# A change to a kernel

A Trainium2 kernel in raw Bass. Each change is traced through the code before it is run; then its result is given, and at the end why.

## The inputs

The reference program's inputs, by name, type and shape:

~~~text
L0_attn_hidden_states: float32 [16, 256, 128]
L0_attn_Wq: float32 [128, 128]
L0_attn_bq: float32 [128]
L0_attn_Wk: float32 [128, 128]
L0_attn_bk: float32 [128]
L0_attn_Wv: float32 [128, 128]
L0_attn_bv: float32 [128]
L0_attn_W1: float32 [128, 128]
L0_attn_b1: float32 [128]
L0_attn_W2: float32 [128, 16]
L0_attn_b2: float32 [16]
L0_ffn_router_w: float32 [32, 128]
L0_ffn_router_bias: float32 [32]
L0_ffn_gate_w: float32 [32, 128, 128]
L0_ffn_up_w: float32 [32, 128, 128]
L0_ffn_down_w: float32 [32, 128, 128]
L0_ffn_sgate_w: float32 [512, 128]
L0_ffn_sup_w: float32 [512, 128]
L0_ffn_sdown_w: float32 [128, 512]
L1_attn_ln1_g: float32 [128]
L1_attn_ln1_b: float32 [128]
L1_attn_ln2_g: float32 [128]
L1_attn_ln2_b: float32 [128]
L1_attn_time_decay: float32 [128]
L1_attn_time_first: float32 [128]
L1_attn_time_mix_k: float32 [128]
L1_attn_time_mix_v: float32 [128]
L1_attn_time_mix_r: float32 [128]
L1_attn_att_Wk: float32 [128, 128]
L1_attn_att_Wv: float32 [128, 128]
L1_attn_att_Wr: float32 [128, 128]
L1_attn_att_Wo: float32 [128, 128]
L1_attn_cm_k: float32 [128]
L1_attn_cm_r: float32 [128]
L1_attn_ffn_Wk: float32 [512, 128]
L1_attn_ffn_Wr: float32 [128, 128]
L1_attn_ffn_Wv: float32 [128, 512]
L1_ffn_shared_w1: float32 [512, 128]
L1_ffn_shared_w2: float32 [128, 512]
L1_ffn_experts_w1: float32 [8, 512, 128]
L1_ffn_experts_w2: float32 [8, 128, 512]
L1_ffn_gate_w: float32 [8, 128]
~~~

## The kernel

This version passes the check below. Parts that the changes do not touch are left out, as marked.

~~~python
import itertools
from contextlib import ExitStack
import numpy as np
import concourse.bass as bass
from concourse import mybir
F32 = mybir.dt.float32
F32R = mybir.dt.float32r
BF16 = mybir.dt.bfloat16
ALU = mybir.AluOpType
ACT = mybir.ActivationFunctionType
AX = mybir.AxisListType
P = 128
NB, T = 16, 256
TILES = NB * T // P
GROUPS = 8
# ... lines 16 to 18 left out
TPB = T // P
N = TILES * P
HEADS, HD = 16, 8
# ... lines 22 to 25 left out
HQ = 4
# ... lines 27 to 30 left out
STD_EPS = 1e-6
FROM = 1
NEVER = -1e38
# ... lines 34 to 39 stand in the diff
    def mark(self, ins):
        self.n += 1
        ins.then_inc(self.sem, 1)
    def wait(self):
        self.eng.wait_ge(self.sem, FROM + self.base + self.n)
# ... lines 45 to 47 left out
def build(nc, a, out):
    top = ExitStack()
    with top:
        def keep(name, cols, dt=F32, rows=P):
            return top.enter_context(nc.sbuf_tensor(name, [rows, cols], dt))
        ready = []
        taken = []
        def ready_semaphores(n):
            engines = (nc.sync, nc.scalar, nc.vector, nc.gpsimd, nc.tensor)
            for i in range(n):
                ready.append(nc.alloc_semaphore(f"ready_{next(serial)}"))
                engines[i % len(engines)].sem_inc(ready[-1], FROM)
# ... lines 60 to 82 left out
        def row_stats(dve, src, done):
            with dve.Fori(0, GROUPS) as g:
                for t in range(TPG):
                    nc.vector.bn_stats(at(stats, g * (TPG * 6) + t * 6, 6),
                                       at(src, g * GW + t * P)).then_inc(done, 1)
            dve.wait_ge(done, FROM + TILES)
# ... lines 89 to 97 left out
        def norm_dve(dve, c, src, stats_done, var_ready, std_ready):
            row_stats(dve, src, stats_done)
            merge_stats(c, stats[:, :], mean[:, :], rstd[:, :], spread[:, :], P // 2)
            dve.sem_inc(var_ready, 1)
            dve.wait_ge(std_ready, FROM + 1)
            c.link(nc.vector.reciprocal(rstd[:, :], rstd[:, :]))
        def norm_act(act, var_ready, std_ready):
            act.wait_ge(var_ready, FROM + 1)
            nc.scalar.activation(rstd[:, :], rstd[:, :], ACT.Sqrt, bias=eps_ln[:, :],
                                 scale=1.0 / P).then_inc(std_ready, 1)
        def norm_rows(dve, src, dst, done, tiles=TPG):
            with dve.Fori(0, GROUPS) as g:
# ... lines 110 to 113 left out
                last.then_inc(done, 1)
        def transposes(pe, src, banks, ready, done, evacuated):
            for g in range(GROUPS):
# ... lines 117 to 122 left out
                last.then_inc(done, 1)
        with ExitStack() as s:
            loaded, made = semaphore("x_loaded"), semaphore("constants_made")
            with nc.Block() as block:
                @block.sync
                def _(sp):
                    sp.dma_start(x_tok[:, :].rearrange("p (b u c) -> p b u c", u=TPB, c=P),
                                 a["x"].rearrange("b (u p) c -> p b u c", p=P)).then_inc(loaded, 16)
                    sp.wait_ge(loaded, FROM + 16)
# ... lines 132 to 137 left out
                def _(pool):
                    nc.gpsimd.memset(ident[:, :], 0.0).then_inc(made, 1)
                    pool.wait_ge(made, FROM + 1)
                    nc.gpsimd.affine_select(out=ident[:, :], in_=ident[:, :], compare_op=ALU.not_equal,
                                            fill=1.0, base=0, pattern=[[-1, P]], channel_multiplier=1)
        attention0(nc, a, locals())
        add_normed(nc, locals())
        experts(nc, a, locals(), 0)
        add_normed(nc, locals())
        clear_semaphores(90)
        rwkv(nc, a, locals())
        add_normed(nc, locals())
        clear_semaphores(50)
        experts(nc, a, locals(), 1)
        add_normed(nc, locals())
        with nc.semaphore("stored") as stored, nc.Block() as block:
            @block.sync
            def _(sp):
                sp.dma_start(out.rearrange("b (u p) c -> p b u c", p=P),
                             x_tok[:, :].rearrange("p (b u c) -> p b u c", u=TPB, c=P)).then_inc(stored, 16)
                sp.wait_ge(stored, 16)
def add_normed(nc, env):
    x_tok, y_tok = env["x_tok"], env["y_tok"]
    with ExitStack() as s:
        sem = lambda n: env["semaphore"](n)
        stats_done, self_done, var_ready, std_ready, normed = map(
            sem, ("stats_done", "dve_done", "var_ready", "std_ready", "normed"))
        with nc.Block() as block:
            @block.vector
            def _(dve):
                c = Chain(dve, self_done)
                env["norm_dve"](dve, c, y_tok, stats_done, var_ready, std_ready)
                env["norm_rows"](dve, y_tok, y_tok, normed)
            @block.scalar
            def _(act):
                env["norm_act"](act, var_ready, std_ready)
            @block.gpsimd
            def _(pool):
                with pool.Fori(0, GROUPS) as g:
                    pool.wait_ge(normed, FROM + g + 1)
                    nc.gpsimd.tensor_tensor(at(x_tok, g * GW, GW), at(x_tok, g * GW, GW),
                                            at(y_tok, g * GW, GW), ALU.add)
def attention0(nc, a, env):
# ... lines 181 to 183 left out
    with phase:
        def sb(name, cols, dt=F32, rows=P):
            return phase.enter_context(nc.sbuf_tensor(name, [rows, cols], dt))
# ... lines 187 to 193 left out
        with ExitStack() as s:
            def tb(name, cols, dt=F32, rows=P):
                return s.enter_context(nc.sbuf_tensor(name, [rows, cols], dt))
# ... lines 197 to 203 left out
            b2 = tb("b2", 1, rows=PR)
            h_fm = tb("h_fm", N)
            qk_tok = tb("qk_tok", LO * 2 * P)
# ... lines 207 to 212 stand in the diff
            stats_done, self_done, var_ready, std_ready = map(
                sem, ("stats_done", "dve_done", "var_ready", "std_ready"))
            rows_ready, fm_ps, fm_sb = sem("rows_ready"), sem("fm_ps"), sem("fm_sb")
            v_ps, v_sb = sem("v_ps"), sem("v_sb")
            qk_ps, qk_sb, turned_ps, turned_sb = map(sem, ("qk_ps", "qk_sb", "turned_ps", "turned_sb"))
# ... lines 218 to 223 left out
            NTURN = 2 * HEADS // TPG
            up = {"q": ps[3], "k": ps[4]}
            down = {"q": ps[5], "k": ps[6]}
            with nc.Block() as block:
                @block.sync
                def _(sp):
                    for n in w:
                        sp.dma_start(w[n][:, :], a[n]).then_inc(weights, 16)
                    for n in b:
                        sp.dma_start(b[n][:, :], a[n]).then_inc(weights, 16)
                    for i, n in enumerate("qk"):
# ... lines 235 to 241 stand in the diff
                @block.gpsimd
# ... lines 243 to 248 stand in the diff
                    pe.wait_ge(weights, FROM + WLOADS * 16)
                    pe.wait_ge(fm_sb, FROM + GROUPS)
                    hf = h_fm[:, :].rearrange("p (b t l) -> p l b t", t=HI, l=LO)
# ... lines 252 to 294 left out
                def _(act):
                    env["norm_act"](act, var_ready, std_ready)
                    with act.Fori(0, GROUPS // 2) as g2:
                        for u in range(2):
                            act.wait_ge(fm_ps, FROM + g2 * 2 + u + 1)
                            nc.scalar.activation(at(h_fm, g2 * (2 * GW) + u * GW, GW), ps[6 + u][:, :],
                                                 ACT.Copy).then_inc(fm_sb, 1)
                    for n in range(2 * NTURN):
                        half, x, hq = n // NTURN, n % NTURN // (NTURN // 2), n % (NTURN // 2)
                        act.wait_ge(turned_ps, FROM + n + 1)
                        dst = rows_fm["qk"[x]][:, :].rearrange("p (b h t) -> p h b t", h=HEADS, t=HI)
                        nc.scalar.activation(
                            dst[:, hq * TPG:(hq + 1) * TPG, half * NB // 2:(half + 1) * NB // 2, :],
                            ps[2 + n % 2][:, :].rearrange("p (h b t) -> p h b t", h=TPG, t=HI),
                            ACT.Copy).then_inc(turned_sb, 1)
                    act.wait_ge(weights, FROM + WLOADS * 16)
                    with act.Fori(0, GROUPS) as g:
                        for x in "qk":
                            act.wait_ge(up_ps[x], FROM + g + 1)
                            act.wait_ge(pr_ps[x], FROM + g)
                            nc.scalar.activation(gelu[x][:, :], up[x][:, :], ACT.Gelu,
                                                 bias=b["b1"][:, :]).then_inc(up_sb[x], 1)
                @block.vector
                def _(dve):
# ... lines 319 to 322 left out
                    for n in range(2 * NQ):
# ... lines 324 to 327 left out
                        nc.vector.tensor_tensor(
                            qk_tok[:, :].rearrange("p (h l d) -> p l h d", l=LO, d=HD)[:, 2 * i:2 * i + 2],
                            ps[n % 2][:, :].rearrange("p (l h d) -> p l h d", l=2, d=HD),
                            b_qk[:, :].rearrange("p (h d) -> p h d", d=HD).unsqueeze(1).broadcast_to(
                                [P, 2, 2 * HEADS, HD]), ALU.add).then_inc(qk_sb, 1)
                    steps = 6 + 2 * BPG
                    with dve.Fori(0, GROUPS) as g:
# ... lines 335 to 343 left out
                        c.link(nc.vector.tensor_tensor(vmean[:, :], sv[:, :, 1], sv[:, :, 4], ALU.add))
                        c.link(nc.vector.tensor_scalar(vmean[:, :], vmean[:, :], 0.5, None, ALU.mult))
# ... lines 346 to 352 stand in the diff
                        dve.wait_ge(vt_ps, FROM + g + 1)
                        nc.vector.tensor_copy(at(v_tok, g * GW, GW), ps[7][:, :]).then_inc(vt_sb, 1)
# ... lines 355 to 365 left out
                        while c.n < steps:
                            dve.sem_inc(v_self, 1)
                            c.n += 1
                        c.wait()
        with ExitStack() as s:
            def tb(name, cols, dt=F32, rows=P):
                return s.enter_context(nc.sbuf_tensor(name, [rows, cols], dt))
            sem = lambda n: env["semaphore"](n)
            psq = [s.enter_context(nc.psum_tensor(f"ps_q{i}", [P, HQ * T], F32)) for i in range(2)]
            pso = [s.enter_context(nc.psum_tensor(f"ps_o{i}", [P, GW], F32)) for i in range(2 * TPB)]
            q_parts = tb("q_parts", N, F32R)
            pick = tb("pick", HEADS * P, F32R)
            q_tok, k_tok = tb("q_tok", TILES * HEADS), tb("k_tok", TILES * HEADS)
            k_sum = tb("k_sum", NB * HEADS)
            qn, kn = tb("qn", T), tb("kn", T)
            hi_r = tb("hi_r", T, F32R, rows=PR)
# ... lines 382 to 388 stand in the diff
            self_done, var_ready, std_ready = map(sem, ("dve_done", "var_ready", "std_ready"))
            prep, qk_rows, qk_ps, qk_sb = sem("prep"), sem("qk_rows"), sem("qk_ps"), sem("qk_sb")
            ksum_ps, ksum_sb = sem("ksum_ps"), sem("ksum_sb")
            pick_made, rows_cleared = sem("pick_made"), sem("rows_cleared")
# ... lines 393 to 400 stand in the diff
            with nc.Block() as block:
                @block.vector
                def _(dve):
# ... lines 404 to 407 left out
                    dve.sem_inc(var_ready, 1)
# ... lines 409 to 412 left out
                    with dve.Fori(0, NB) as b_:
                        c = Chain(dve, prep, b_ * steps)
                        dve.wait_ge(qk_ps, FROM + b_)
                        c.mark(nc.vector.tensor_scalar(qn[0:PR, :], at(proj["q"], b_ * T, T), at(pmean["q"], b_, 1),
                                                       at(rs, b_, 1), ALU.subtract, ALU.mult))
                        c.link(nc.vector.tensor_scalar(kn[0:PR, :], at(proj["k"], b_ * T, T), at(pmean["k"], b_, 1),
                                                       at(rs, b_, 1), ALU.subtract, ALU.mult))
                        dve.sem_inc(qk_rows, 1)
                        nc.vector.tensor_copy(q_parts[0:HR, bass.ds(b_ * T, T)], qn[0:HR, :])
                        c.link(nc.vector.tensor_copy(hi_r[HR:PR, :], qn[HR:PR, :]))
                        c.link(nc.vector.tensor_tensor(q_parts[HR:PR, bass.ds(b_ * T, T)], qn[HR:PR, :],
# ... lines 424 to 445 stand in the diff
                                last = nc.vector.tensor_reduce(
                                    sums[:, o:o + HALF * VC].rearrange("p (h r) -> p h r", r=VC),
                                    pso[u * 2 + half][:, 0:HALF * HV].rearrange("p (h s r) -> p h r s", s=PARTS, r=VC),
                                    axis=AX.X, op=ALU.add)
                        last.then_inc(sums_out, 1)
                        dve.wait_ge(sums_out, FROM + b_ + 1)
                        S = sums[:, :].rearrange("p (h r) -> p h r", r=VC)
                        q = at(q_tok, b_ * (TPB * HEADS), TPB * HEADS)
                        q_b = q.unsqueeze(2).broadcast_to([P, TPB * HEADS, HD])
# ... lines 455 to 458 left out
                        c.mark(nc.vector.tensor_tensor(n1[:, :], n1[:, :], S[:, :, 2 * HD + 1], ALU.subtract))
                        ks = at(k_sum, b_ * HEADS, HEADS).unsqueeze(1).broadcast_to([P, TPB, HEADS])
                        c.mark(nc.vector.tensor_tensor(n2[:, :].rearrange("p (u h) -> p u h", h=HEADS),
                                                       n2[:, :].rearrange("p (u h) -> p u h", h=HEADS), ks, ALU.subtract))
                        c.link(nc.vector.tensor_tensor(num3, num3, S[:, :, HD:2 * HD], ALU.subtract))
                        c.link(nc.vector.scalar_tensor_tensor(n1[:, :], n1[:, :], 2.0, n2[:, :], ALU.mult, ALU.subtract))
                        c.link(nc.vector.tensor_scalar(n1[:, :], n1[:, :], 1e-4, None, ALU.max))
                        c.link(nc.vector.reciprocal(n1[:, :], n1[:, :]))
                        c.link(nc.vector.tensor_scalar(n1[:, :], n1[:, :], 2.0, None, ALU.mult))
# ... lines 468 to 473 stand in the diff
                    nc.scalar.activation(pvar["q"][:, :], pvar["q"][:, :], ACT.Sqrt, bias=eps_std[0:PR, :],
                                         scale=0.5 / T).then_inc(std_ready, 1)
                    with act.Fori(0, NB) as b_:
                        act.wait_ge(qk_ps, FROM + b_ + 1)
                        for x, dst in enumerate((q_tok, k_tok)):
                            last = nc.scalar.activation(
                                at(dst, b_ * (TPB * HEADS), TPB * HEADS).rearrange("p (u h) -> p u h", h=HEADS),
                                pso[0][:, x * TPB * P:(x + 1) * TPB * P].rearrange(
                                    "p (u h) -> p u h", h=P)[:, :, 0:HEADS], ACT.Copy)
                        last.then_inc(qk_sb, 1)
                        act.wait_ge(ksum_ps, FROM + b_ + 1)
                        nc.scalar.activation(at(k_sum, b_ * HEADS, HEADS), pso[1][:, 0:HEADS],
# ... lines 486 to 502 stand in the diff
                    nc.gpsimd.memset(kn[PR:P, :], 0.0).then_inc(rows_cleared, 1)
                    nc.gpsimd.memset(q_parts[PR:P, :].bitcast(F32), 0.0).then_inc(rows_cleared, 1)
                    pool.wait_ge(rows_cleared, FROM + 3)
                    nc.gpsimd.memset(pick[:, :].bitcast(F32), 0.0).then_inc(pick_made, 1)
                    pool.wait_ge(pick_made, FROM + 1)
                    for r in range(2):
                        dst = pick[r * HR:r * HR + HR, :].rearrange("p (h t) -> p h t", t=P)
                        nc.gpsimd.affine_select(out=dst, in_=pick[r * HR:r * HR + HR, :].bitcast(F32).rearrange(
# ... lines 511 to 518 stand in the diff
                            for j in range(TPB):
                                tile = b2_ * (2 * TPB) + u * TPB + j
                                part = vals[u][:, j * HEADS * HV:(j + 1) * HEADS * HV].rearrange(
                                    "p (h s r) -> p h s r", s=PARTS, r=VC)
                                pool.wait_ge(qk_sb, FROM + b2_ * 2 + u + 1)
                                pool.wait_ge(hi_ready, FROM + tile)
                                v3 = at(v_tok, tile * P, P).rearrange("p (h r) -> p h r", r=HD)
                                k2 = at(k_tok, tile * HEADS, HEADS)
# ... lines 527 to 533 stand in the diff
                                pool.wait_ge(mid_ready, FROM + tile + 1)
                                ins = nc.gpsimd.tensor_tensor(part[:, :, 2, :], r3, part[:, :, 1, :], ALU.subtract)
                            ins.then_inc(vals_ready, 1)
                @block.tensor
                def _(pe):
                    pe.wait_ge(rows_cleared, FROM + 3)
                    with pe.Fori(0, NB) as b_:
                        pe.wait_ge(qk_rows, FROM + b_ + 1)
                        pe.wait_ge(qk_sb, FROM + b_)
                        for x, src in enumerate((qn, kn)):
                            for t in range(TPB):
                                o = (x * TPB + t) * P
                                last = nc.tensor.transpose(pso[0][:, o:o + P], src[:, t * P:(t + 1) * P],
# ... lines 547 to 550 left out
                        for t in range(TPB):
                            last = nc.tensor.matmul(pso[1][:, 0:HEADS], ones[:, :],
                                                    at(k_tok, b_ * (TPB * HEADS) + t * HEADS, HEADS),
# ... lines 554 to 597 stand in the diff
    E, K = ((E0, K0), (E1, K1))[layer]
    CH = 1 if gated else CH1
    pre = f"e{layer}_"
# ... lines 601 to 609 left out
    with phase:
        def sb(name, cols, dt=F32, rows=P):
            return phase.enter_context(nc.sbuf_tensor(pre + name, [rows, cols], dt))
# ... lines 613 to 621 left out
        with ExitStack() as s:
            def tb(name, cols, dt=F32, rows=P):
                return s.enter_context(nc.sbuf_tensor(pre + name, [rows, cols], dt))
# ... lines 625 to 627 left out
            bias = tb("bias", E)
# ... lines 629 to 652 left out
            with nc.Block() as block:
                @block.sync
                def _(sp):
                    sp.dma_start(router[:, :], a["router" if gated else "gate_w1"]).then_inc(small, 16)
                    if gated:
                        sp.dma_start(bias[:, :], a["router_bias"].partition_broadcast(P)).then_inc(small, 16)
                    for i, (n, o) in enumerate(pieces):
                        if i >= 2:
                            sp.wait_ge(lo_made, FROM + i - 1)
                        sp.dma_start(stage[i % 2][:, :], a[n][:, o:o + SC]).then_inc(staged[i % 2], 16)
                    for n in w_down:
                        sp.dma_start(w_down[n][:, :], a[n]).then_inc(downs, 16)
                    if gated:
                        sp.wait_ge(downs, FROM + 16 * len(w_down))
                @block.gpsimd
                def _(pool):
                    for i, (n, o) in enumerate(pieces):
# ... lines 670 to 672 left out
                        nc.gpsimd.tensor_tensor(w_lo[n][:, o:o + SC], stage[i % 2][:, :],
                                                w_hi[n][:, o:o + SC].bitcast(F32), ALU.subtract).then_inc(lo_made, 1)
# ... lines 675 to 709 left out
                def _(act):
                    env["norm_act"](act, var_ready, std_ready)
                    for g in range(GROUPS):
# ... lines 713 to 716 left out
                        nc.scalar.activation(h_fm[g % 2][:, :], ps[g % 2][:, :], ACT.Copy).then_inc(fm_sb, 1)
# ... lines 718 to 720 left out
                    if not gated:
                        for g in range(GROUPS):
                            act.wait_ge(gates_ps, FROM + g + 1)
                            nc.scalar.activation(gates_fm[0:2 * E, g * GW:(g + 1) * GW], ps[g % 2][0:2 * E, :],
                                                 ACT.Copy).then_inc(gates_sb, 1)
                @block.vector
                def _(dve):
# ... lines 728 to 733 left out
                    for g in range(GROUPS):
# ... lines 735 to 737 left out
                        nc.vector.tensor_tensor(h_lo[:, o:o + GW], h_fm[g % 2][:, :],
                                                h_hi[:, o:o + GW].bitcast(F32), ALU.subtract).then_inc(split, 1)
# ... lines 740 to 753 left out
                    if gated:
                        nc.vector.tensor_tensor(L[:, :, 0:E], L[:, :, 0:E], first, ALU.subtract).then_inc(shifted, 1)
# ... lines 756 to 795 left out
        with ExitStack() as s:
            def tb(name, cols, dt=F32, rows=P):
                return s.enter_context(nc.sbuf_tensor(pre + name, [rows, cols], dt))
            sem = lambda n: env["semaphore"](pre + n)
            NU = 3
# ... lines 801 to 825 left out
            with nc.Block() as block:
                @block.tensor
                def _(pe):
                    with pe.Fori(0, GROUPS) as g:
# ... lines 830 to 835 left out
                        for n in range(steps + 1):
                            if n < steps:
                                kind, i = units[n // CH]
                                gate, up, o = first_weights(kind, i, n % CH)
                                before = g * steps + (n - NU + 1 if n >= NU - 1 else 0)
# ... lines 841 to 859 left out
                def _(act):
                    with act.Fori(0, GROUPS) as g:
                        for n in range(steps):
                            if gated:
                                act.wait_ge(gate_ps, FROM + g * steps + n + 1)
                                before = g * steps + (n - NU + 1 if n >= NU - 1 else 0)
# ... lines 866 to 908 left out
def plain_experts(nc, env, pre, h_hi, h_lo, w_hi, w_lo, gates_fm, selector):
# ... lines 910 to 913 left out
    NU = 4
    LAG = 3
    with ExitStack() as s:
        def tb(name, cols, dt=F32, rows=P):
            return s.enter_context(nc.sbuf_tensor(pre + name, [rows, cols], dt))
        sem = lambda n: env["semaphore"](pre + n)
# ... lines 920 to 1033 left out
def rwkv(nc, a, env):
# ... lines 1035 to 1037 left out
    with phase:
        def sb(name, cols, dt=F32, rows=P):
            return phase.enter_context(nc.sbuf_tensor("c_" + name, [rows, cols], dt))
# ... lines 1041 to 1048 left out
        def load_norm_transpose(tag, src, to_h, gname, bname, dst, first):
            with ExitStack() as s:
# ... lines 1051 to 1056 left out
                with nc.Block() as block:
# ... lines 1058 to 1084 left out
                    def _(act):
# ... lines 1086 to 1091 left out
                        for g in range(GROUPS):
                            act.wait_ge(fm_ps, FROM + g + 1)
                            o = g * BPG * W1T
                            nc.scalar.activation(
                                dst[:, o:o + BPG * W1T].rearrange("p (b t) -> p b t", t=W1T)[:, :, 1:W1T],
                                ps[g % 2][:, :].rearrange("p (b t) -> p b t", t=T), ACT.Identity,
                                bias=vec[bname][:, :], scale=vec[gname][:, :]).then_inc(fm_sb, 1)
# ... lines 1099 to 1107 left out
        with ExitStack() as rkv:
            k_all, v_all, r_all = (rkv.enter_context(nc.sbuf_tensor(n, [P, N], F32)) for n in ("k_all", "v_all", "r_all"))
            with ExitStack() as s:
                def tb(name, cols, dt=F32, rows=P):
                    return s.enter_context(nc.sbuf_tensor(name, [rows, cols], dt))
# ... lines 1113 to 1123 left out
                with nc.Block() as block:
# ... lines 1125 to 1132 left out
                    def _(pe):
                        with pe.Fori(0, GROUPS // 2) as g2:
                            for u in range(2):
                                for n in names:
                                    pe.wait_ge(mix_ready[n], FROM + g2 * 2 + u + 1)
                                    pe.wait_ge(out_sb[n], FROM + g2 * 2)
# ... lines 1139 to 1141 left out
                    def _(act):
                        with act.Fori(0, GROUPS // 2) as g2:
                            for u in range(2):
                                for n, dst in zip(names, (k_all, v_all, r_all)):
                                    act.wait_ge(out_ps[n], FROM + g2 * 2 + u + 1)
                                    nc.scalar.activation(at(dst, g2 * (2 * GW) + u * GW, GW), ps[n][u][:, :],
                                                         ACT.Sigmoid if n == "r" else ACT.Copy).then_inc(out_sb[n], 1)
            with ExitStack() as s:
                def tb(name, cols, dt=F32, rows=P):
                    return s.enter_context(nc.sbuf_tensor("s_" + name, [rows, cols], dt))
# ... lines 1152 to 1167 left out
                with nc.Block() as block:
                    @block.vector
                    def _(dve):
# ... lines 1171 to 1179 left out
                        with dve.Fori(0, GROUPS) as g:
# ... lines 1181 to 1187 left out
                            was, now = b3(peak[:, :], W1T)[:, :, 0:T], b3(peak[:, :], W1T)[:, :, 1:W1T]
# ... lines 1189 to 1194 left out
                            nc.vector.scalar_tensor_tensor(e[3], k3, u_, b3(peak_out[:, :]), ALU.add,
                                                           ALU.subtract).then_inc(diffs, 1)
                        steps = 7
                        with dve.Fori(0, GROUPS // 2) as g2:
                            for u in range(2):
# ... lines 1200 to 1220 left out
                                nc.vector.tensor_tensor(wkv[:, :], num[:, :], den[:, :], ALU.mult).then_inc(wkv_ready, 1)
# ... lines 1222 to 1232 left out
                    def _(pool):
                        with pool.Fori(0, GROUPS // 2) as g2:
                            for u in range(2):
                                pool.wait_ge(exped, FROM + g2 * 2 + u + 1)
                                pool.wait_ge(vs_used, FROM + g2 * 2)
# ... lines 1238 to 1240 left out
                                nc.gpsimd.tensor_tensor(out_v[u][:, :], e[3], v, ALU.mult).then_inc(vs_ready, 1)
# ... lines 1242 to 1250 left out
        with ExitStack() as s:
            def tb(name, cols, dt=F32, rows=P):
                return s.enter_context(nc.sbuf_tensor("f_" + name, [rows, cols], dt))
# ... lines 1254 to 1260 left out
            ps_k = [s.enter_context(nc.psum_tensor(f"c5_k{i}", [P, GW], F32)) for i in range(CH_RWKV)]
            ps_r = s.enter_context(nc.psum_tensor("c5_r", [P, GW], F32))
            ps_v = [s.enter_context(nc.psum_tensor(f"c5_v{i}", [P, GW], F32)) for i in range(2)]
# ... lines 1264 to 1279 stand in the diff
                    def mix(g, u):
                        c = Chain(dve, own, g * 2)
                        if not (is_at(g, 0) or is_at(g, 1)):
# ... lines 1283 to 1285 left out
                    def step(g, u):
                        if is_at(g, 0):
                            mix(0, 0)
                        if not (is_at(g, GROUPS - 1) or is_at(g, GROUPS)):
                            mix(g + 1, 1 - u)
                        if not is_at(g, GROUPS):
                            if not (is_at(g, 0) or is_at(g, 1)):
                                dve.wait_ge(v_ps, FROM + g - 1)
                            for i in range(CH_RWKV):
                                dve.wait_ge(k_sb, FROM + g * CH_RWKV + i + 1)
                                nc.vector.scalar_tensor_tensor(
                                    kk[u][i][:, :], first[i][:, :], 0.0, first[i][:, :],
                                    ALU.max, ALU.mult).then_inc(kk_ready, 1)
# ... lines 1299 to 1309 stand in the diff
                        if not is_at(g, GROUPS):
                            pe.wait_ge(mix_ready, FROM + g + 1)
                            for i in range(CH_RWKV):
                                pe.wait_ge(k_sb, FROM + g * CH_RWKV)
                                nc.tensor.matmul(ps_k[i][:, :], mats["ffn_Wk"][:, i * P:(i + 1) * P],
                                                 mix_k[u][:, :], start=True, stop=True).then_inc(k_ps, 1)
                            pe.wait_ge(r_sb, FROM + g)
                            for t in range(TPG):
                                last = nc.tensor.matmul(ps_r[:, t * P:(t + 1) * P], mix_r[u][:, t * P:(t + 1) * P],
# ... lines 1319 to 1326 stand in the diff
                                    last = nc.tensor.matmul(
                                        ps_v[1 - u][:, t * P:(t + 1) * P], kk[1 - u][i][:, t * P:(t + 1) * P],
# ... lines 1329 to 1335 stand in the diff
                        for u in range(2):
                            for i in range(CH_RWKV):
                                act.wait_ge(k_ps, FROM + g2 * (2 * CH_RWKV) + u * CH_RWKV + i + 1)
                                act.wait_ge(kk_ready, FROM + g2 * (2 * CH_RWKV) + u * CH_RWKV)
                                nc.scalar.activation(first[i][:, :], ps_k[i][:, :], ACT.Copy).then_inc(k_sb, 1)
                            act.wait_ge(r_ps, FROM + g2 * 2 + u + 1)
                            act.wait_ge(prod_ready, FROM + g2 * 2)
                            nc.scalar.activation(sig[u][:, :], ps_r[:, :], ACT.Sigmoid).then_inc(r_sb, 1)
                @block.gpsimd
                def _(pool):
                    with pool.Fori(0, GROUPS // 2) as g2:
                        for u in range(2):
                            pool.wait_ge(prod_ready, FROM + g2 * 2 + u + 1)
                            o = g2 * (2 * GW) + u * GW
                            nc.gpsimd.tensor_tensor(at(y_tok, o, GW), prod[u][:, :], at(h_tok, o, GW),
                                                    ALU.add).then_inc(y_out, 1)
# ... lines 1352 to 1389 left out
~~~

## The check

Each version is built for the chip and then run in the instruction-level simulator with its race detector on. The run must end, and the outputs must be finite and agree with the reference within bounds. A version can fail by a data race, a semaphore race, a deadlock, NaN or inf, wrong values, a read of memory that it has not written, or a refusal by the build. The simulator fills memory that was never written with NaN and refuses most reads of bytes that still belong to an earlier tile.

## Change 1, to the kernel above

~~~diff
--- before.py
+++ after.py
@@ -34,6 +34,16 @@
 OUTSIDE = -3e38
 def at(tile, start, size=P):
     return tile[:, bass.ds(start, size)]
+def pipelined(eng, n, step):
+    assert n % 2 == 0
+    step(0, 0)
+    with eng.Fori(0, n // 2 - 1) as i2:
+        step(i2 * 2 + 1, 1)
+        step(i2 * 2 + 2, 0)
+    step(n - 1, 1)
+    step(n, 0)
+def is_at(i, n):
+    return isinstance(i, int) and i == n
 class Chain:
     def __init__(self, eng, sem, base=0):
         self.eng, self.sem, self.base, self.n = eng, sem, base, 0
@@ -207,6 +217,7 @@
             rows_fm = {"q": h_tok, "k": y_tok}
             v_fm, v_cent = tb("v_fm", GW), tb("v_cent", GW)
             gelu = {x: tb(f"gelu_{x}", GW) for x in "qk"}
+            part_weight = tb("part_weight", 1)
             vstat, vmean = tb("vstat", BPG * 6), tb("vmean", BPG)
             weights, cleared = sem("weights"), sem("w2_cleared")
             WLOADS = len(w) + len(b) + 4 + 4
@@ -235,7 +246,7 @@
                         sp.dma_start(w_qk[:, i * P:(i + 1) * P], a["W" + n]).then_inc(weights, 16)
                         sp.dma_start(b_qk[:, i * P:(i + 1) * P],
                                      a["b" + n].rearrange("c o -> o c").partition_broadcast(P)).then_inc(weights, 16)
-                    sp.wait_ge(cleared, FROM + 2)
+                    sp.wait_ge(cleared, FROM + 4)
                     for r in range(2):
                         sp.dma_start(w2[:, r * HR:r * HR + HEADS], a["W2"]).then_inc(weights, 16)
                         sp.dma_start(b2[r * HR:r * HR + HEADS, :], a["b2"]).then_inc(weights, 16)
@@ -243,6 +254,9 @@
                 def _(pool):
                     nc.gpsimd.memset(w2[:, :], 0.0).then_inc(cleared, 1)
                     nc.gpsimd.memset(b2[:, :], 0.0).then_inc(cleared, 1)
+                    pool.wait_ge(cleared, FROM + 2)
+                    nc.gpsimd.memset(part_weight[0:P // 2, :], 1.0).then_inc(cleared, 1)
+                    nc.gpsimd.memset(part_weight[P // 2:P, :], 0.5).then_inc(cleared, 1)
                 @block.tensor
                 def _(pe):
                     env["transposes"](pe, h_tok, ps[6:8], rows_ready, fm_ps, fm_sb)
@@ -346,7 +360,8 @@
                         dve.wait_ge(vt_ps, FROM + g)
                         for i in range(BPG):
                             last = nc.vector.tensor_scalar(v_cent[:, i * T:(i + 1) * T], v_fm[:, i * T:(i + 1) * T],
-                                                           vmean[:, i:i + 1], None, ALU.subtract)
+                                                           vmean[:, i:i + 1], part_weight[:, :],
+                                                           ALU.subtract, ALU.mult)
                             c.mark(last)
                         c.wait()
                         dve.sem_inc(centred, 1)
@@ -382,7 +397,11 @@
             cols = tb("cols", HEADS * VC)
             rest = tb("rest", HEADS * VC)
             vals = [tb(f"vals{i}", TPB * HEADS * PARTS * VC, BF16) for i in range(2)]
-            mask = [[tb(f"mask{i}{j}", HQ * T, BF16) for j in range(TPB)] for i in range(2)]
+            QS = HEADS // HQ
+            mask = [[[tb(f"mask{u}{q}{j}", HQ * T, BF16) for j in range(TPB)] for q in range(QS)] for u in range(2)]
+            ones_bf = tb("ones_bf", P, BF16)
+            head_weight = tb("head_weight", HEADS)
+            k_neg = [tb(f"k_neg{u}", TPB * HEADS) for u in range(2)]
             sums = tb("sums", TPB * HEADS * VC)
             num = tb("num", T)
             n1, n2 = tb("n1", TPB * HEADS), tb("n2", TPB * HEADS)
@@ -393,8 +412,8 @@
             cols_self, cols_ready, hi_ready, mid_ready, rest_ready = map(
                 sem, ("cols_self", "cols_ready", "hi_ready", "mid_ready", "rest_ready"))
             vals_ready = sem("vals_ready")
-            q_ps, mask_ready, masked, sums_out, vals_used = map(
-                sem, ("q_ps", "mask_ready", "masked", "sums_out", "vals_used"))
+            q_ps_dve, q_ps_act, masks_dve, masks_act, neg_ready, masked, sums_out = map(
+                sem, ("q_ps_dve", "q_ps_act", "masks_dve", "masks_act", "neg_ready", "masked", "sums_out"))
             batch_self = sem("batch_self")
             HALF = HEADS // 2
             HV = PARTS * VC
@@ -424,22 +443,19 @@
                                                        hi_r[HR:PR, :].bitcast(F32), ALU.subtract))
                         assert c.n == steps
                     steps = 11
-                    with dve.Fori(0, NB) as b_:
-                        for hq in range(HEADS // HQ):
-                            i = hq % 2
-                            dve.wait_ge(q_ps, FROM + b_ * (HEADS // HQ) + hq + 1)
-                            if hq >= 2:
-                                dve.wait_ge(masked, FROM + b_ * (HEADS // HQ) + hq - 1)
-                            else:
-                                dve.wait_ge(masked, FROM + b_ * (HEADS // HQ))
+                    def masks(b_, parity):
+                        for quad in range(QS // 2):
+                            dve.wait_ge(q_ps_dve, FROM + b_ * (QS // 2) + quad + 1)
                             for j in range(TPB):
-                                keys = k_tok[:, bass.ds(b_ * (TPB * HEADS) + j * HEADS + hq * HQ, HQ)]
-                                nc.vector.tensor_tensor(
-                                    mask[i][j][:, :].rearrange("p (h t) -> p h t", t=T),
-                                    psq[i][:, :].rearrange("p (h t) -> p h t", t=T),
-                                    keys.unsqueeze(2).broadcast_to([P, HQ, T]), ALU.is_ge).then_inc(mask_ready, 1)
+                                keys = k_tok[:, bass.ds(b_ * (TPB * HEADS) + j * HEADS + quad * HQ, HQ)]
+                                last = nc.vector.tensor_tensor(
+                                    mask[parity][quad][j][:, :].rearrange("p (h t) -> p h t", t=T),
+                                    psq[0][:, :].rearrange("p (h t) -> p h t", t=T),
+                                    keys.unsqueeze(2).broadcast_to([P, HQ, T]), ALU.is_ge)
+                            last.then_inc(masks_dve, 1)
+                    def results(b_):
                         c = Chain(dve, batch_self, b_ * steps)
-                        dve.wait_ge(masked, FROM + (b_ + 1) * (HEADS // HQ))
+                        dve.wait_ge(masked, FROM + (b_ + 1) * QS)
                         for u in range(TPB):
                             for half in range(2):
                                 o = (u * HEADS + half * HALF) * VC
@@ -468,6 +484,12 @@
                         c.link(nc.vector.tensor_tensor(at(y_tok, b_ * T, T).rearrange("p (h r) -> p h r", r=HD), num3,
                                                        n1[:, :].unsqueeze(2).broadcast_to([P, TPB * HEADS, HD]), ALU.mult))
                         assert c.n == steps, c.n
+                    def step(b_, parity):
+                        if not is_at(b_, NB):
+                            masks(b_, parity)
+                        if not is_at(b_, 0):
+                            results(b_ - 1)
+                    pipelined(dve, NB, step)
                 @block.scalar
                 def _(act):
                     act.wait_ge(var_ready, FROM + 1)
@@ -486,17 +508,34 @@
                                              ACT.Copy).then_inc(ksum_sb, 1)
                     with act.Fori(0, NB // 2) as b2_:
                         for u in range(2):
-                            act.wait_ge(vals_used, FROM + b2_ * 2 + u)
+                            act.wait_ge(q_ps_act, FROM + b2_ * QS + u * (QS // 2) + 1)
+                            nc.scalar.activation(k_neg[u][:, :], at(k_tok, b2_ * (2 * TPB * HEADS) + u * TPB * HEADS,
+                                                                    TPB * HEADS),
+                                                 ACT.Copy, scale=-1.0).then_inc(neg_ready, 1)
                             for j in range(TPB):
                                 tile = b2_ * (2 * TPB) + u * TPB + j
                                 part = vals[u][:, j * HEADS * HV:(j + 1) * HEADS * HV].rearrange(
                                     "p (h s r) -> p h s r", s=PARTS, r=VC)
+                                def signs(keys):
+                                    for h in range(HQ):
+                                        head = (QS // 2 + j) * HQ + h
+                                        last = nc.scalar.activation(
+                                            mask[u][QS // 2 + j][keys][:, h * T:(h + 1) * T],
+                                            psq[1][:, h * T:(h + 1) * T], ACT.Sign,
+                                            bias=k_neg[u][:, keys * HEADS + head:keys * HEADS + head + 1])
+                                    return last
                                 act.wait_ge(cols_ready, FROM + tile + 1)
                                 nc.scalar.activation(part[:, :, 0, :], cols[:, :].rearrange(
                                     "p (h r) -> p h r", r=VC), ACT.Copy).then_inc(hi_ready, 1)
+                                if j == 0:
+                                    act.wait_ge(neg_ready, FROM + b2_ * 2 + u + 1)
+                                else:
+                                    act.wait_ge(q_ps_act, FROM + b2_ * QS + u * (QS // 2) + 2)
+                                signs(0)
                                 act.wait_ge(rest_ready, FROM + tile + 1)
                                 nc.scalar.activation(part[:, :, 1, :], rest[:, :].rearrange(
                                     "p (h r) -> p h r", r=VC), ACT.Copy).then_inc(mid_ready, 1)
+                                signs(1).then_inc(masks_act, 1)
                 @block.gpsimd
                 def _(pool):
                     nc.gpsimd.memset(qn[PR:P, :], 0.0).then_inc(rows_cleared, 1)
@@ -511,8 +550,12 @@
                             "p (h t) -> p h t", t=P), compare_op=ALU.not_equal, fill=1.0, base=0,
                             pattern=[[-1, HEADS], [0, P]], channel_multiplier=1).then_inc(pick_made, 1)
                     pool.wait_ge(pick_made, FROM + 3)
+                    nc.gpsimd.memset(ones_bf[:, :], 1.0).then_inc(pick_made, 1)
+                    nc.gpsimd.memset(head_weight[:, 0:HALF], 1.0).then_inc(pick_made, 1)
+                    nc.gpsimd.memset(head_weight[:, HALF:HEADS], 0.5).then_inc(pick_made, 1)
+                    pool.wait_ge(pick_made, FROM + 6)
                     c3 = cols[:, :].rearrange("p (h r) -> p h r", r=VC)
-                    nc.gpsimd.memset(c3[:, :, 2 * HD:2 * HD + 1], 1.0)
+                    nc.gpsimd.tensor_copy(c3[:, :, 2 * HD], head_weight[:, :])
                     r3 = rest[:, :].rearrange("p (h r) -> p h r", r=VC)
                     with pool.Fori(0, NB // 2) as b2_:
                         for u in range(2):
@@ -527,7 +570,8 @@
                                 nc.gpsimd.tensor_copy(c3[:, :, 0:HD], v3)
                                 nc.gpsimd.tensor_tensor(c3[:, :, HD:2 * HD], v3,
                                                         k2.unsqueeze(2).broadcast_to([P, HEADS, HD]), ALU.mult)
-                                nc.gpsimd.tensor_copy(c3[:, :, 2 * HD + 1], k2).then_inc(cols_ready, 1)
+                                nc.gpsimd.tensor_tensor(c3[:, :, 2 * HD + 1], k2, head_weight[:, :],
+                                                        ALU.mult).then_inc(cols_ready, 1)
                                 pool.wait_ge(hi_ready, FROM + tile + 1)
                                 pool.wait_ge(mid_ready, FROM + tile)
                                 nc.gpsimd.tensor_tensor(r3, c3, part[:, :, 0, :], ALU.subtract).then_inc(rest_ready, 1)
@@ -554,44 +598,60 @@
                                                     start=(t == 0), stop=(t == TPB - 1))
                         last.then_inc(ksum_ps, 1)
                     pe.wait_ge(ksum_sb, FROM + NB)
-                    pe.wait_ge(pick_made, FROM + 3)
+                    pe.wait_ge(pick_made, FROM + 6)
                     pe.wait_ge(prep, FROM + NB * 4)
-                    def spread_q(b_, hq, n):
-                        i = hq % 2
+                    def spread_q(b_, quad):
+                        on_dve = quad < QS // 2
+                        done, read = (q_ps_dve, masks_dve) if on_dve else (q_ps_act, masks_act)
+                        nth = quad % (QS // 2)
+                        pe.wait_ge(read, FROM + b_ * (QS // 2) + nth)
                         for h in range(HQ):
-                            last = nc.tensor.matmul(psq[i][:, h * T:(h + 1) * T],
-                                                    pick[:, (hq * HQ + h) * P:(hq * HQ + h + 1) * P],
+                            last = nc.tensor.matmul(psq[0 if on_dve else 1][:, h * T:(h + 1) * T],
+                                                    pick[:, (quad * HQ + h) * P:(quad * HQ + h + 1) * P],
                                                     q_parts[:, bass.ds(b_ * T, T)], start=True, stop=True)
-                        last.then_inc(q_ps, 1)
-                    QS = HEADS // HQ
-                    with pe.Fori(0, NB // 2) as b2_:
-                        for u in range(2):
-                            b_ = b2_ * 2 + u
-                            for hq in range(QS):
-                                i = hq % 2
-                                if hq == 0:
-                                    pe.wait_ge(mask_ready, FROM + b_ * (QS * TPB))
-                                    spread_q(b_, 0, 0)
-                                    spread_q(b_, 1, 0)
-                                elif hq < QS - 1:
-                                    pe.wait_ge(mask_ready, FROM + (b_ * QS + hq) * TPB)
-                                    spread_q(b_, hq + 1, 0)
-                                pe.wait_ge(mask_ready, FROM + (b_ * QS + hq + 1) * TPB)
-                                if hq == 0:
-                                    pe.wait_ge(vals_ready, FROM + b_ + 1)
-                                    pe.wait_ge(sums_out, FROM + b_)
-                                for h in range(HQ):
-                                    head = hq * HQ + h
-                                    o = (head % HALF) * HV
-                                    for ic in range(TPB):
-                                        for j in range(TPB):
-                                            vo = (j * HEADS + head) * HV
-                                            last = nc.tensor.matmul(
-                                                pso[ic * 2 + head // HALF][:, o:o + HV],
-                                                mask[i][j][:, h * T + ic * P:h * T + ic * P + P],
-                                                vals[u][:, vo:vo + HV], start=(j == 0), stop=(j == TPB - 1))
-                                last.then_inc(masked, 1)
-                            pe.sem_inc(vals_used, 1)
+                        last.then_inc(done, 1)
+                    def mask_values(b_, parity, quad):
+                        signs = quad >= QS // 2
+                        if quad == 0:
+                            pe.wait_ge(masks_dve, FROM + (b_ + 1) * (QS // 2))
+                            pe.wait_ge(vals_ready, FROM + b_ + 1)
+                            pe.wait_ge(sums_out, FROM + b_)
+                        if quad == QS // 2:
+                            pe.wait_ge(masks_act, FROM + (b_ + 1) * (QS // 2))
+                            for ic in range(TPB):
+                                for j in range(TPB):
+                                    vo = (j * HEADS + HALF) * HV
+                                    nc.tensor.matmul(pso[ic * 2 + 1][:, 0:HALF * HV], ones_bf[:, :],
+                                                     vals[parity][:, vo:vo + HALF * HV], start=(j == 0), stop=False,
+                                                     skip_group_check=True)
+                        for h in range(HQ):
+                            head = quad * HQ + h
+                            o = (head % HALF) * HV
+                            for ic in range(TPB):
+                                for j in range(TPB):
+                                    vo = (j * HEADS + head) * HV
+                                    last = nc.tensor.matmul(
+                                        pso[ic * 2 + head // HALF][:, o:o + HV],
+                                        mask[parity][quad][j][:, h * T + ic * P:h * T + ic * P + P],
+                                        vals[parity][:, vo:vo + HV], start=(j == 0 and not signs),
+                                        stop=(j == TPB - 1), skip_group_check=True)
+                        last.then_inc(masked, 1)
+                    def step(b_, parity):
+                        now, before = not is_at(b_, NB), not is_at(b_, 0)
+                        if now:
+                            spread_q(b_, 0)
+                            spread_q(b_, 2)
+                        if before:
+                            mask_values(b_ - 1, 1 - parity, 0)
+                            mask_values(b_ - 1, 1 - parity, 1)
+                        if now:
+                            spread_q(b_, 1)
+                        if before:
+                            mask_values(b_ - 1, 1 - parity, 2)
+                            mask_values(b_ - 1, 1 - parity, 3)
+                        if now:
+                            spread_q(b_, 3)
+                    pipelined(pe, NB, step)
 def experts(nc, a, env, layer):
     x_tok, y_tok, h_tok, ident = env["x_tok"], env["y_tok"], env["h_tok"], env["ident"]
     gated = layer == 0
@@ -1264,16 +1324,6 @@
             first = [tb(f"first{i}", GW) for i in range(CH_RWKV)]
             own, mix_ready, k_ps, k_sb, kk_ready, r_ps, r_sb, v_ps, prod_ready, y_out = map(
                 sem, ("own", "mix_ready", "k_ps", "k_sb", "kk_ready", "r_ps", "r_sb", "v_ps", "prod_ready", "y_out"))
-            assert GROUPS % 2 == 0
-            def pipelined(eng, step):
-                step(0, 0)
-                with eng.Fori(0, GROUPS // 2 - 1) as g2:
-                    step(g2 * 2 + 1, 1)
-                    step(g2 * 2 + 2, 0)
-                step(GROUPS - 1, 1)
-                step(GROUPS, 0)
-            def is_at(g, n):
-                return isinstance(g, int) and g == n
             with nc.Block() as block:
                 @block.vector
                 def _(dve):
@@ -1299,11 +1349,10 @@
                         if not is_at(g, 0):
                             dve.wait_ge(r_sb, FROM + g)
                             dve.wait_ge(v_ps, FROM + g)
-                            if not is_at(g, 1):
-                                dve.wait_ge(y_out, FROM + g - 2)
+                            dve.wait_ge(y_out, FROM + g - 1)
                             nc.vector.tensor_tensor(prod[1 - u][:, :], ps_v[1 - u][:, :], sig[1 - u][:, :],
                                                     ALU.mult).then_inc(prod_ready, 1)
-                    pipelined(dve, step)
+                    pipelined(dve, GROUPS, step)
                 @block.tensor
                 def _(pe):
                     def step(g, u):
@@ -1319,8 +1368,7 @@
                                                         mats["ffn_Wr"][:, :], start=True, stop=True)
                             last.then_inc(r_ps, 1)
                         if not is_at(g, 0):
-                            if not is_at(g, 1):
-                                pe.wait_ge(prod_ready, FROM + g - 2)
+                            pe.wait_ge(prod_ready, FROM + g - 1)
                             for i in range(CH_RWKV):
                                 pe.wait_ge(kk_ready, FROM + (g - 1) * CH_RWKV + i + 1)
                                 for t in range(TPG):
@@ -1329,7 +1377,7 @@
                                         mats["ffn_Wv"][:, i * P:(i + 1) * P], start=(i == 0 and t == 0),
                                         stop=(i == CH_RWKV - 1), skip_group_check=True)
                             last.then_inc(v_ps, 1)
-                    pipelined(pe, step)
+                    pipelined(pe, GROUPS, step)
                 @block.scalar
                 def _(act):
                     with act.Fori(0, GROUPS // 2) as g2:
~~~

### Trace

1. Hunks, in order.
 - `pipelined` and `is_at` become module level with an `n` argument.
 - `part_weight` [P,1] F32 is added; `cleared` goes from 2 to 4.
 - `v_cent` gets a second scalar operand and a multiply.
 - Masks grow from 4 to 16 bf16 tiles; `ones_bf`, `head_weight`, `k_neg[2]` are new.
 - `q_ps`, `mask_ready`, `vals_used` give way to `q_ps_dve`, `q_ps_act`, `masks_dve`, `masks_act`, `neg_ready`.
 - DVE builds quads 0 and 1 from `psq[0]`; results lag one batch.
 - ACT builds quads 2 and 3 with `Sign` from `psq[1]`.
 - Pool adds three memsets (`pick_made` 3 to 6) and weights two columns.
 - PE is pipelined, with a ones matmul opening the upper half banks.
 - rwkv: `y_out` and `prod_ready` waits become `g - 1` with no guard.

2. `part_weight`: who orders DVE's read after Pool's two memsets? SP waits `cleared, FROM + 4` before its four w2/b2 loads. These are part of `WLOADS`, and PE waits `weights, FROM + WLOADS * 16` before its projection matmuls. The v projection feeding `v_fm` comes from PE after that, so the read follows transitively. Rows 0-63 and 64-127 are both written. Both pointer scalars are F32, as a shared scalar dtype requires.

3. Algebra. Partitions 64-127 of `v_cent` are heads 8-15 (HD=8), so v, kv, the constant and k are all halved exactly for heads at or above `HALF`. Sign is 2m-1, so the ones sum plus the sign sum over halved values is the sum of m times the full value. At q=k the sign is 0, not 1; does a tie matter? It contributes half of v and half of kv, but the results take q·S_v − S_kv, where a tied term is zero either way. The tie is harmless. `n2` and `k_sum` use unweighted `k_tok`, as before.

4. `pick_made`: 1 memset, 2 selects, 3 new memsets make 6. Pool waits 6 before reading `head_weight`; PE waits 6 before reading `ones_bf`. `HALF` is defined before the block. The weight column of `cols` precedes the first `cols_ready` on the same queue, on each core's own partitions.

5. Loop bounds: NB=16 gives `Fori(0, 7)`, steps 1 to 14, then 15 with parity 1 and 16 with parity 0. At step 1 `mask_values(0, 0, ...)`; at step 16 `mask_values(15, 1, ...)`. `results` sees batches 0 to 15. Eleven links per batch still match `steps`.

6. PE and DVE on `psq[0]`. Each `psq` is 1024 fp32, two banks; two of them plus four `pso` banks fill the eight exactly. `spread_q(b,0)` waits `masks_dve` FROM+2b, and `spread_q(b,1)` waits FROM+2b+1. The increment sits on the second key tile's comparison; DVE is strict FIFO, so the first tile's read is over too. At b=0 the values are FROM and FROM+1, the latter met by DVE's quad 0. No bank is written under a reader.

7. `psq[1]`: ACT increments `masks_act` on the last Sign of `signs(1)`, after `signs(0)`. `spread_q(b,3)` waits FROM+2b+1, and `spread_q(b+1,2)` waits FROM+2b+2. Heads are `(2 + j) * 4 + h`; for j=0 that is quad 2, for j=1 quad 3, with both key tiles covered. ACT waits `q_ps_act` 2b+1, then 2b+2 for j=1. Matching.

8. `k_neg`: ACT reads `k_tok` after `q_ps_act`, issued by PE after `ksum_sb` FROM+NB. The read by Sign is closed by `neg_ready` FROM+2·b2+u+1. The rewrite two batches later follows `spread_q(b+2,2)`, which waits for all signs of b+1.

9. `vals_used` is removed: may ACT overwrite `vals[u]` for b while PE reads b-2? ACT first waits for `spread_q(b,2)` in PE step b. `mask_values(b-2, ..., 3)` was issued in step b-1. The Trainium skill states, on its TensorE page, that matmuls start and complete in program order, so that increment proves those reads finished. The same argument guards `mask[u][2..3]` on ACT, and `q_ps_dve` guards `mask[u][0..1]` on DVE. Pool's third part follows ACT's first two.

10. `pso`: `mask_values(b,0)` waits `sums_out` FROM+b, so batch b-1's reductions are over before any of the four banks is written. The first use follows `ksum_sb`, whose ACT instructions come after the `qk_sb` ones. The upper bank is opened by a ones matmul over 0:HALF·HV. VC is read up to index 2·HD+1=17, so at 18 and three parts this is 432 columns, under 512. `start=(j == 0)` clears and writes; every later sign matmul has start False and adds on set bits. No start falls in that bank until the next batch. In the lower bank each head finishes j=0,1 before another start in that bank clears the bits.

11. Deadlock? Step 0: PE spreads 0 and 2; quad 1 needs DVE's quad 0; quad 3 needs ACT's j=0, which needs Pool's `cols_ready` and `rest_ready` for tile 0, neither dependent on a PE instruction after those two spreads. Step 1: quads 0 and 2 need the rest of batch 0, and all four of its spreads are issued. `vals_ready` FROM+1 needs ACT's j=1, already fed. DVE's quad 1 for batch 1 needs PE's `mask_values(0,0..1)`, which need only `sums_out` FROM. `results(0)` waits `masked` FROM+4, produced before PE step 2. Middle, b=8: `mask_values(7,0)` wants `sums_out` FROM+7, from `results(6)` in DVE step 7, whose `masked` FROM+28 came in PE step 7. Last: step 16 only drains. No cycle.

12. rwkv. At g=1 both new waits are at FROM. At g=2, PE wants `prod_ready` FROM+1, from DVE step 1, fed by `v_ps` of PE step 1. DVE wants `y_out` FROM+1, which Pool gives after that product. At g=8 the values are FROM+7 in both, again from step 7. ACT's even-group wait for `prod_ready` FROM+g is met in DVE step g, which needs only `r_sb` FROM+g, the previous groups. The waits are stricter, without a cycle.

13. Space: masks add 24 KiB. Visible phase buffers are five 16 KiB token tiles, `proj` at perhaps 32, `pick` 8, masks 32, `vals` about 7 and roughly 15 of small ones, near 175 KiB of about 208. The total cannot be formed exactly from printed lines. Semaphores in the phase rise by two; the pool size behind `ready_semaphores` is left out.

14. `Copy` with scale -1 and `Sign` with a [P,1] F32 bias fit ACTIVATE's affine. `ones_bf` and `vals` are both bf16. Pool touches only SBUF.

15. Weighing: no printed line yields a fault. The riskiest new access is ACT's overwrite of `vals[u]` and masks, closed by `act.wait_ge(q_ps_act, FROM + b2_ * QS + u * (QS // 2) + 1)` with in-order matmuls. The residual risk is the unseen semaphore and space budget. The forecast is a pass.

Verdict before the run: it passes the check (chance of passing: 86 in 100).

### Result

The version passed the check.

## Why change 1 passed

A near version failed with a data race:

~~~text
RaceCondition: Serialization hazard (Pool instruction with Q7 core 4 writing SBUF partitions 64-79 then Pool instruction with Q7 core 0 writing SBUF partitions 64-79): the earlier instruction is Pool instruction #8 and engine Pool is only synchronized with Pool instructions through #7 when the current instruction issues; two Q7 cores both reading, or both writing, the same 16 SBUF partitions at the same time can corrupt data and hang the Pool engine (seen on trn2 hardware). Make the Pool engine wait for the earlier instruction's completion before it issues the current one.
Earlier instruction:
[cut]
~~~

From that version to this one:

~~~diff
--- before.py
+++ after.py
@@ -153,6 +153,12 @@
         attention0(nc, a, locals())
         add_normed(nc, locals())
+        experts(nc, a, locals(), 0)
+        add_normed(nc, locals())
         clear_semaphores(90)
+        rwkv(nc, a, locals())
+        add_normed(nc, locals())
         clear_semaphores(50)
+        experts(nc, a, locals(), 1)
+        add_normed(nc, locals())
         with nc.semaphore("stored") as stored, nc.Block() as block:
             @block.sync
@@ -249,4 +255,5 @@
                     nc.gpsimd.memset(w2[:, :], 0.0).then_inc(cleared, 1)
                     nc.gpsimd.memset(b2[:, :], 0.0).then_inc(cleared, 1)
+                    pool.wait_ge(cleared, FROM + 2)
                     nc.gpsimd.memset(part_weight[0:P // 2, :], 1.0).then_inc(cleared, 1)
                     nc.gpsimd.memset(part_weight[P // 2:P, :], 0.5).then_inc(cleared, 1)
@@ -642,8 +649,7 @@
                         if before:
                             mask_values(b_ - 1, 1 - parity, 2)
+                            mask_values(b_ - 1, 1 - parity, 3)
                         if now:
                             spread_q(b_, 3)
-                        if before:
-                            mask_values(b_ - 1, 1 - parity, 3)
                     pipelined(pe, NB, step)
 def experts(nc, a, env, layer):
~~~

The easiest place to break was Pool's own setup of `part_weight`. The memset of `part_weight[P // 2:P, :]` starts at partition 64, so its core 0 writes partitions 64-79. An earlier memset starting at partition 0 and reaching that far, `w2[:, :]`, writes 64-79 with core 4.

Queue order on Pool does not hold one core back for another. The Trainium skill's GPSIMD reference says consecutive Pool instructions are no barrier between cores. The message supplies the deciding rule, that two cores must not write the same 16 partitions at once, even into different buffers.

`pool.wait_ge(cleared, FROM + 2)` makes Pool wait for both memsets. The near version lacked it and failed with exactly core 4, then core 0, on 64-79. Its #8 is likely the `w2` memset: Pool is synchronized through #7, and no wait stands between the `w2` and `b2` memsets. The message does not name it, and the row counts are left out. The near version's other differences, the absent stages and the place of `mask_values(b_ - 1, 1 - parity, 3)`, do not touch that pair.

The two `part_weight` memsets need no wait between them: they cover partitions 0-63 and 64-127. After the `affine_select` calls on rows from `r * HR`, the full-height memsets are guarded by `pool.wait_ge(pick_made, FROM + 3)`.

On a chip. No chip run of this version is shown, and a pass in the simulator leaves that open.

The trace in hindsight. The outcome was right, but the trace missed the riskiest place. Step 2 checked only DVE's read of `part_weight`, never Pool's memsets against each other. Steps 6, 7, 9 and 10 soundly close the PSUM and buffer reuse.

Step 5, "Eleven links per batch": eleven counted increments, some of them `c.mark`. Step 11, "which need only `sums_out` FROM": also `masks_dve` FROM+2 and `vals_ready` FROM+1, both from batch 0, so no cycle. Step 12, "needs only `r_sb` FROM+g": DVE also waits for `v_ps` FROM+g and `y_out` FROM+g-1, and before them, while g is below GROUPS, for group g's `k_sb`, which ACT gives before its own `prod_ready` wait; still no cycle.

Step 13 rested on left-out sizes and the unseen semaphore budget; the pass settles both for this build. Step 2 assumed the left-out v projection.

To carry over. When a change adds a Pool instruction that starts at a nonzero partition, recount its Q7 cores from that start. Then check that Pool waits for, or drains after, any earlier Pool instruction in which another core reads the same 16 partitions where this one reads, or writes them where this one writes, even in an unrelated buffer.
